# A change to a kernel

A Trainium2 kernel in Tile for eight cores. Each change is traced through the code before it is run; then its result is given, and at the end why.

## The inputs

From the reference program:

~~~python
kernel_name = 'mk_macaron_d1_jaxref_r8_8325b7'
~~~

The reference program's inputs, by name, type and shape, before any split over the cores:

~~~text
L0_attn_x: bfloat16 [32, 256, 128]
L0_attn_A_log: bfloat16 [128, 16]
L0_attn_B_param: bfloat16 [128, 16]
L0_attn_C_param: bfloat16 [128, 16]
L0_attn_log_dt: bfloat16 [128]
L0_attn_in_w: bfloat16 [256, 128]
L0_attn_in_b: bfloat16 [256]
L0_attn_out_w: bfloat16 [128, 128]
L0_attn_out_b: bfloat16 [128]
L0_attn_ln_g: bfloat16 [128]
L0_attn_ln_b: bfloat16 [128]
L0_ffn_gamma_x: bfloat16 [128]
L0_ffn_gamma_slot: bfloat16 [128]
L0_ffn_slot_embeds: bfloat16 [8, 64, 128]
L0_ffn_w1: bfloat16 [128, 512]
L0_ffn_w2: bfloat16 [512, 128]
~~~

## The kernel

This version passes the check below.

~~~python
import concourse.bass as bass
from concourse import mybir
BF = mybir.dt.bfloat16
F32 = mybir.dt.float32
ALU = mybir.AluOpType
ACTF = mybir.ActivationFunctionType
AX = mybir.AxisListType
ET = mybir.EngineType
NSEQ = 4
EPS = 1e-5
SHARD = ("core_a", "core_b", "hbm")
ORDER = """
k0 sq0 sq1 st.0.0 st.0.1 gv ag.0.0 ag.0.1 se0.0 ba.0.0.P st.0.3 sp.0 ba.0.1.V se0.1 st.0.2 pw.0.0 se.0 k1 ag.0.2 k2c
wm.22 stt.0 sp.1 ag.0.3 k2 nx.0.0.V sT.0 pw.0.1 k2a k2d se.1 wm.2 tr.0.0 p1 k2b k2e xT.0.0.A ba.0.2.P ba.0.3.V nb.0.1
stt.1 k3 pw.0.2 L1.0.0.0 pw.0.3 M1.0.0.0 sT.1 wm.1 k4 nx.0.1.A p3 L1.0.0.1 k5 L2.0.0.0 L2.0.0.1 M1.0.0.1 tr.0.1
M2.0.0.1 xT.0.1.A D1.0.0 wm.2 L1.0.1.0 M2.0.0.0 L1.0.1.1 A2.0.0.1 M1.0.1.0 L2.0.1.0 D2.0.0 E1.0.0.1 A2.0.0.0 M1.0.1.1
A1.0.0.0 E1.0.0.0 A1.0.0.1 M2.0.1.0 L2.0.1.1 E2.0.0.0 D1.0.1 M2.0.1.1 E2.0.0.1 SL.0.0.0 A2.0.1.0 p2 SL.0.0.1 D2.0.1
E1.0.1.0 A2.0.1.1 A1.0.1.0 RC.0.0.0 E1.0.1.1 RC.0.0.1 A1.0.1.1 nx.0.3.V SL.0.1.0 SN.0.0.0.A SN.0.0.1.V tr.0.3 SL.0.1.1
nx.0.2.V E2.0.1.0 TQ.0.0 xT.0.3.V E2.0.1.1 tr.0.2 RC.0.1.1 RC.0.1.0 L1.0.3.0 ST.0.0.V SN.0.1.1.A L1.0.3.1 SN.0.1.0.V
UP.0.0.2 M1.0.3.0 xT.0.2.A UP.0.0.3 GE.0.0.2 TQ.0.1 M1.0.3.1 UP.0.0.1 L2.0.3.0 ST.0.1.V L2.0.3.1 D1.0.3 M2.0.3.0
GE.0.0.1 M2.0.3.1 UP.0.1.3 A2.0.3.0 GE.0.0.3 UP.0.1.1 D2.0.3 GE.0.1.3 A2.0.3.1 UP.0.1.2 GE.0.1.1 A1.0.3.0 UP.0.1.0
GE.0.1.2 A1.0.3.1 UP.0.0.0 GE.0.1.0 GE.0.0.0 L1.0.2.0 DN.0.1.0 E2.0.3.1 M1.0.2.0 DN.0.0.0 L1.0.2.1 DN.0.0.1 M1.0.2.1
DN.0.1.1 DN.0.0.2 DN.0.1.2 E1.0.3.0 D1.0.2 DN.0.0.3 E2.0.3.0 L2.0.2.0 PR.0.0.0.V DN.0.1.3 E1.0.3.1 PR.0.0.1.V L2.0.2.1
CB.0.0.0 PR.0.1.1.V PR.0.1.0.A SL.0.3.0 M2.0.2.1 CB.0.0.1 SL.0.3.1 M2.0.2.0 CB.0.1.0 A2.0.2.1 RC.0.3.1 rd.0.0 D2.0.2
RC.0.3.0 A2.0.2.0 SN.0.3.1.V SN.0.3.0.A CB.0.1.1 CX.0.0 A1.0.2.0 E1.0.2.1 TQ.0.3 rd.0.1 s1.0 E1.0.2.0 A1.0.2.1
ST.0.3.V E2.0.2.0 sa.0 SL.0.2.0 CX.0.1 sb.0.P UP.0.3.0 E2.0.2.1 s2.0 SL.0.2.1 r1.0.V s1.1 GE.0.3.0 UP.0.3.3 UP.0.3.1
r2.0 RC.0.2.1 RC.0.2.0 sa.1 UP.0.3.2 SN.0.2.0.V SN.0.2.1.V sb.1.V s3.0.V TQ.0.2 s2.1 GE.0.3.1 DN.0.3.0 r1.1.V ST.0.2.V
s4.0 GE.0.3.2 r2.1 s3.1.V DN.0.3.1 GE.0.3.3 UP.0.2.1 s5.0.V UP.0.2.2 GE.0.2.1 rb.1.0 UP.0.2.0 rb.1.1 rb.0.0 rb.0.1
UP.0.2.3 GE.0.2.2 s4.1 DN.0.3.2 GE.0.2.3 s5.1.V s6.0 GE.0.2.0 DN.0.3.3 sz.0 s7.0.A PR.0.3.0.V DN.0.2.0 r3.1.1.A
PR.0.3.1.V s6.1 r3.1.0.A DN.0.2.1 s7.1.V s8.0 sz.1 r3.0.0.A DN.0.2.2 s9.0 SU.0 CB.0.3.0 s8.1 r3.0.1.A DN.0.2.3 s9.1
CB.0.3.1 PR.0.2.0.A PR.0.2.1.V oa.0 rd.0.3 oa.1 CX.0.3 CB.0.2.0 CV.0.0 s1.3 CB.0.2.1 CV.0.1 sa.3 rd.0.2 sb.3.V r1.3.V
CV.0.2 CX.0.2 s2.3 YS.0.0.A CV.0.3 s1.2 r2.3 YS.0.1.A sn.3 sa.2 s3.3.A SY.0 sb.2.V r1.2.V rb.3.0 rb.3.1 s2.2 r3.3.0.A
wm.5 s4.3 r2.2 r3.3.1.A s3.2.V s5.3.A wm.1 ty.0 r3.2.0.P oa.3 yg.0 s4.2 oo.0 r3.2.1.P s6.3 s5.2.A tc.0 ty.1 sz.3
s7.3.A x2.0.V s6.2 s8.3 yg.1 oa.2 st.1.0 s7.2.A sz.2 s9.3 oo.1 SU.1 s8.2 ag.1.0 tc.1 ba.1.0.P s9.2 pw.1.0 x2.1.P
nb.1.0 nx.1.0.A wm.7 CV.1.0 st.1.1 CV.1.1 tr.1.0 ag.1.1 CV.1.2 YS.1.0.A ba.1.1.P xT.1.0.A pw.1.1 CV.1.3 L1.1.0.0
YS.1.1.A L1.1.0.1 nb.1.1 M1.1.0.0 L2.1.0.0 nx.1.1.A SY.1 L2.1.0.1 M1.1.0.1 tr.1.1 M2.1.0.1 D1.1.0 xT.1.1.A ty.2
M2.1.0.0 ty.3 A2.1.0.1 yg.2 A2.1.0.0 D2.1.0 E1.1.0.1 yg.3 oo.2 oo.3 A1.1.0.1 tc.2 A1.1.0.0 tc.3 x2.2.P L1.1.1.0
L1.1.1.1 M1.1.1.0 L2.1.1.0 E1.1.0.0 x2.3.P L2.1.1.1 M1.1.1.1 E2.1.0.0 SL.1.0.0 E2.1.0.1 SL.1.0.1 M2.1.1.1 D1.1.1
RC.1.0.0 RC.1.0.1 M2.1.1.0 A2.1.1.1 SN.1.0.1.A SN.1.0.0.V E1.1.1.1 A2.1.1.0 D2.1.1 st.1.2 TQ.1.0 E1.1.1.0 st.1.3
A1.1.1.1 A1.1.1.0 ST.1.0.A ag.1.2 ag.1.3 SL.1.1.0 ba.1.2.P E2.1.1.1 ba.1.3.P SL.1.1.1 pw.1.2 UP.1.0.3 E2.1.1.0
RC.1.1.1 UP.1.0.1 RC.1.1.0 SN.1.1.1.V pw.1.3 GE.1.0.3 UP.1.0.0 SN.1.1.0.V UP.1.0.2 nx.1.2.V nx.1.3.P TQ.1.1 ST.1.1.V
tr.1.2 xT.1.2.V GE.1.0.1 UP.1.1.3 UP.1.1.2 GE.1.0.0 L1.1.2.0 L1.1.2.1 GE.1.0.2 M1.1.2.0 L2.1.2.0 L2.1.2.1 GE.1.1.2
M2.1.2.0 UP.1.1.1 GE.1.1.3 tr.1.3 DN.1.0.0 M2.1.2.1 GE.1.1.1 DN.1.0.1 M1.1.2.1 DN.1.0.2 xT.1.3.A D2.1.2 UP.1.1.0
DN.1.0.3 D1.1.2 GE.1.1.0 A1.1.2.1 PR.1.0.0.V A1.1.2.0 E2.1.2.1 PR.1.0.1.V DN.1.1.0 A2.1.2.0 A2.1.2.1 DN.1.1.1 L1.1.3.0
L1.1.3.1 M1.1.3.0 E1.1.2.0 DN.1.1.2 L2.1.3.0 E2.1.2.0 M1.1.3.1 DN.1.1.3 SL.1.2.0 E1.1.2.1 M2.1.3.0 L2.1.3.1 D1.1.3
PR.1.1.1.A CB.1.0.0 PR.1.1.0.A M2.1.3.1 SL.1.2.1 CB.1.1.0 RC.1.2.1 RC.1.2.0 D2.1.3 A2.1.3.1 SN.1.2.1.A SN.1.2.0.V
CB.1.1.1 A1.1.3.0 E1.1.3.1 rd.1.1 TQ.1.2 CX.1.1 E2.1.3.0 A2.1.3.0 A1.1.3.1 ST.1.2.V E1.1.3.0 BC.1 CB.1.0.1 UP.1.2.0
E2.1.3.1 rd.1.0 UP.1.2.2 CX.1.0 UP.1.2.3 GE.1.2.0 UP.1.2.1 SL.1.3.0 BC.0 SL.1.3.1 RC.1.3.1 RC.1.3.0 SN.1.3.1.V
GE.1.2.1 DN.1.2.0 SN.1.3.0.V GE.1.2.2 DN.1.2.1 TQ.1.3 GE.1.2.3 DN.1.2.2 ST.1.3.V DN.1.2.3 UP.1.3.2 PR.1.2.0.A
PR.1.2.1.V UP.1.3.0 GE.1.3.2 UP.1.3.1 CB.1.2.0 GE.1.3.0 UP.1.3.3 CB.1.2.1 GE.1.3.1 DN.1.3.0 rd.1.2 GE.1.3.3 DN.1.3.1
CX.1.2 DN.1.3.2 DN.1.3.3 BC.2 PR.1.3.0.A PR.1.3.1.V CB.1.3.0 CB.1.3.1 rd.1.3 CX.1.3 BC.3
""".split()
def input_shard_spec():
    return {
        "L0_attn_x": (SHARD, None, None),
        "L0_attn_A_log": (SHARD, None),
        "L0_attn_B_param": (SHARD, None),
        "L0_attn_C_param": (SHARD, None),
        "L0_attn_log_dt": (SHARD,),
    }
class Seq:
    pass
def kernel(tc, ins, outs):
    nc = tc.nc
    out = outs[0]
    V, S, G, T = nc.vector, nc.scalar, nc.gpsimd, nc.tensor
    kpad = nc.dram_tensor("kpad", [16, 512], BF)
    with (
        tc.sbuf_pool(name="const", bufs=1) as cp,
        tc.sbuf_pool(name="seq", bufs=4) as sp,
        tc.psum_pool(name="psb", bufs=8) as pb,
    ):
        us = [cp.tile([128, 512], BF, name=f"us{p}") for p in range(2)]
        ur = [cp.tile([128, 8, 64], BF, name=f"ur{p}") for p in range(2)]
        yr = [cp.tile([128, 8, 64], BF, name=f"yr{p}") for p in range(2)]
        every = [cp.tile([128, 8, 256], BF, name=f"every{b}") for b in range(NSEQ)]
        with tc.collective(
            replica_groups=[list(range(8))],
            shared_outs=[t[:] for t in ur + yr + every],
            sems=12,
        ) as cc:
            x_in = ins["L0_attn_x"]
            xall = cp.tile([128, NSEQ, 2, 128], BF, name="xall")
            xb = [xall[:, b] for b in range(NSEQ)]
            seb = cp.tile([128, 4, 128], BF, name="seb")
            vecs = cp.tile([128, 4], BF, name="vecs")
            par = cp.tile([128, 3, 2], BF, name="par")
            ldt = cp.tile([128, 2], BF, name="ldt")
            w1b = cp.tile([128, 512], BF, name="w1b")
            w2b = cp.tile([128, 4, 128], BF, name="w2b")
            inw = cp.tile([128, 2, 128], BF, name="inw")
            outw = cp.tile([128, 128], BF, name="outw")
            bzm = cp.tile([128, 256], BF, name="bzm")
            obm = cp.tile([128, 128], BF, name="obm")
            def load_vec(i, nm):
                nc.sync.dma_start(out=vecs[:, i : i + 1], in_=ins[nm][:].rearrange("(p o) -> p o", o=1))
            with tc.manual_schedule(engines={ET.SP}):
                nc.scalar.dma_start(out=xall[:, 0], in_=x_in[0].rearrange("(p g) d -> p g d", g=2))
                nc.sync.dma_start(
                    out=seb[:], in_=ins["L0_ffn_slot_embeds"][:, :, :].rearrange("(q e) t d -> (e t) q d", e=2)
                )
                nc.sync.dma_start(out=xall[:, 1:], in_=x_in[1:].rearrange("b (p g) d -> p b g d", g=2))
                load_vec(0, "L0_ffn_gamma_x")
                load_vec(1, "L0_ffn_gamma_slot")
                for i, nm in enumerate(["L0_attn_A_log", "L0_attn_B_param", "L0_attn_C_param"]):
                    nc.sync.dma_start(out=par[:, i], in_=ins[nm][:, :].rearrange("(j d) n -> (d n) j", j=2))
                for j in range(2):
                    nc.sync.dma_start(
                        out=ldt[:, j : j + 1], in_=bass.AP(ins["L0_attn_log_dt"], 8 * j, [[1, 8], [0, 16], [1, 1]])
                    )
                nc.sync.dma_start(out=inw[:], in_=ins["L0_attn_in_w"][:, :].rearrange("(q p) d -> p q d", p=128))
                nc.sync.dma_start(out=outw[:], in_=ins["L0_attn_out_w"][:, :])
                load_vec(2, "L0_attn_ln_g")
                load_vec(3, "L0_attn_ln_b")
                nc.sync.dma_start(out=w1b[:], in_=ins["L0_ffn_w1"][:, :])
                nc.sync.dma_start(out=w2b[:], in_=ins["L0_ffn_w2"][:, :].rearrange("(q p) d -> p q d", p=128))
            ones = cp.tile([128, 512], BF, name="ones")
            V.memset(ones[:], 1.0)
            mhalf = cp.tile([128, 4], F32, name="mhalf")
            V.memset(mhalf[:], -0.5)
            sqd = cp.tile([128, 128], BF, name="sqd")
            sqv = cp.tile([128, 128], BF, name="sqv")
            S.activation(sqd[:, 0:1], ones[:, 0:1], ACTF.Exp)
            ident = cp.tile([128, 128], BF, name="ident")
            flip = cp.tile([128, 128], BF, name="flip")
            zero_reg = G.to_reg(0.0)
            xh = [cp.tile([128, 2, 129], BF, name=f"xh{b}") for b in range(NSEQ)]
            pr = [cp.tile([128, 4, 129], BF, name=f"pr{b}") for b in range(NSEQ)]
            with tc.manual_schedule(engines={ET.Pool}):
                G.affine_select(
                    out=ident[:], in_=ones[:, 0:128], pattern=[[-1, 128]], compare_op=ALU.is_equal,
                    fill=zero_reg, base=0, channel_multiplier=1,
                )
                for t in xh + pr:
                    G.memset(t[:, :, 128:129], 1.0)
                G.memset(bzm[:], 0.0)
                G.memset(obm[:], 0.0)
                G.affine_select(
                    out=flip[:], in_=ones[:, 0:128], pattern=[[1, 128]], compare_op=ALU.is_equal,
                    fill=zero_reg, base=-127, channel_multiplier=1,
                )
            nc.sync.dma_start(out=bzm[0:1, :], in_=ins["L0_attn_in_b"][:].rearrange("(o d) -> o d", o=1))
            nc.sync.dma_start(out=obm[0:1, :], in_=ins["L0_attn_out_b"][:].rearrange("(o d) -> o d", o=1))
            vf = cp.tile([128, 4], F32, name="vf")
            gxs = cp.tile([128, 1], F32, name="gxs")
            gx, gs, lng, lnb = (vf[:, i : i + 1] for i in range(4))
            seT = cp.tile([128, 512], BF, name="seT")
            w1s = cp.tile([128, 512], BF, name="w1s")
            w2h = cp.tile([128, 4, 128], BF, name="w2h")
            ssum = cp.tile([128, 4], F32, name="ssum")
            sbase = cp.tile([128, 4], F32, name="sbase")
            srs = cp.tile([128, 4], F32, name="srs")
            sen = cp.tile([128, 4, 128], BF, name="sen")
            toe = cp.tile([128, 16, 2, 129], BF, name="toe")
            ks = cp.tile([16, 2, 256], BF, name="ks")
            pw = cp.tile([128, 2, 256], BF, name="pw")
            dcb = cp.tile([128, 2, 16], BF, name="dcb")
            tl = cp.tile([128, 2, 128], F32, name="tl")
            sel = cp.tile([128, 2, 16], BF, name="sel")
            sel2 = cp.tile([128, 2, 16], BF, name="sel2")
            dt = cp.tile([128, 2], F32, name="dt")
            la = cp.tile([128, 2], F32, name="la")
            cb = cp.tile([128, 2], F32, name="cb")
            inT = cp.tile([128, 256], BF, name="inT")
            owT = cp.tile([128, 128], BF, name="owT")
            bb = cp.tile([128, 256], BF, name="bb")
            x1 = [cp.tile([128, 2, 128], F32, name=f"x1_{b}") for b in range(NSEQ)]
            x2 = [cp.tile([128, 2, 128], F32, name=f"x2_{b}") for b in range(NSEQ)]
            res = [cp.tile([128, 2, 128], BF, name=f"res_{b}") for b in range(NSEQ)]
            gT = cp.tile([128, NSEQ, 256], BF, name="gT")
            Q = {(f, b): Seq() for f in range(2) for b in range(NSEQ)}
            SQ = [Seq() for _ in range(NSEQ)]
            PQ = [Seq() for _ in range(2)]
            g = Seq()
            g.r = [Seq() for _ in range(NSEQ)]
            xs = [xb, x2]
            def bank(shape, dtype, nm):
                return pb.tile(shape, dtype, tag="b", name=nm)
            def copy(e, o, i):
                if e == "A":
                    S.copy(o, i)
                else:
                    V.tensor_copy(o, i)
            def eng(e):
                return G if e == "P" else V
            def stats(q, x):
                q.st = sp.tile([128, 2, 6], F32, tag="st", name="st")
                for h in range(2):
                    V.bn_stats(q.st[:, h], x[:, h])
            def aggr(q):
                q.mv = sp.tile([128, 2, 2], F32, tag="mv", name="mv")
                for h in range(2):
                    V.bn_aggr(q.mv[:, h], q.st[:, h])
            def normed(e, dst, x, q, hs=(0, 1)):
                for h in hs:
                    if e == "A":
                        S.activation(dst[:, h, 0:128], x[:, h], ACTF.Identity, bias=q.nb[:, h : h + 1],
                                     scale=q.rs[:, h : h + 1])
                    else:
                        (V if e == "V" else G).tensor_scalar(
                            dst[:, h, 0:128], x[:, h], q.mv[:, h, 0:1], q.rs[:, h : h + 1], ALU.subtract, ALU.mult
                        )
            def negmean(q, tag):
                q.nb = sp.tile([128, 2], F32, tag=tag, name=tag)
                V.scalar_tensor_tensor(q.nb[:], q.mv[:, :, 0], -1.0, q.rs[:], op0=ALU.mult, op1=ALU.mult)
            class Blocks:
                def wm(k):
                    w = bank([128, 256], F32, "wm")
                    for _ in range(k):
                        T.matmul(w[:], lhsT=ones[:, 0:128], rhs=ones[:, 0:256], start=True, stop=True)
                def sq0():
                    for q in range(2):
                        S.activation(sqd[:], seb[:, q], ACTF.Square, accum_out=ssum[:, q : q + 1])
                def sq1():
                    for q in range(2, 4):
                        V.scalar_tensor_tensor(sqv[:], seb[:, q], 1.0, seb[:, q], op0=ALU.mult, op1=ALU.mult,
                                               accum_out=ssum[:, q : q + 1])
                def se0(i):
                    V.tensor_scalar(sbase[:, 2 * i : 2 * i + 2], ssum[:, 2 * i : 2 * i + 2], 1e-24, 1.0 / 128.0,
                                    ALU.max, ALU.mult)
                def sp(i):
                    G.tensor_tensor(srs[:, 2 * i : 2 * i + 2], sbase[:, 2 * i : 2 * i + 2], mhalf[:, 0:2], ALU.pow)
                def se(i):
                    for q in (2 * i, 2 * i + 1):
                        V.tensor_scalar(sen[:, q], seb[:, q], srs[:, q : q + 1], None, ALU.mult)
                def stt(i):
                    if i == 0:
                        g.tp = bank([128, 512], BF, "tpS")
                    for q in (2 * i, 2 * i + 1):
                        T.transpose(g.tp[:, q * 128 : (q + 1) * 128], sen[:, q, :], ident[:])
                def gv():
                    V.tensor_copy(vf[:, 0:2], vecs[:, 0:2])
                    V.tensor_mul(gxs[:], gx, gs)
                def sT(i):
                    S.activation(seT[:, i * 256 : (i + 1) * 256], g.tp[:, i * 256 : (i + 1) * 256], ACTF.Copy,
                                 scale=gxs[:])
                def k0():
                    G.iota(tl[:], pattern=[[1, 2], [2, 128]], base=0, channel_multiplier=0,
                           allow_small_or_imprecise_dtypes=True)
                    G.affine_select(
                        out=sel[:], in_=ones[:, 0:32].rearrange("p (j d) -> p j d", j=2), pattern=[[128, 2], [-16, 16]],
                        compare_op=ALU.is_ge, fill=zero_reg, base=0, channel_multiplier=1,
                    )
                    G.affine_select(
                        out=sel2[:], in_=sel[:], pattern=[[-128, 2], [16, 16]],
                        compare_op=ALU.is_ge, fill=zero_reg, base=15, channel_multiplier=-1,
                    )
                    G.memset(ks[:, :, 0:128], 0.0)
                def k1():
                    S.activation(la[:], par[:, 0], ACTF.Exp)
                    S.activation(dt[:], ldt[:], ACTF.Exp)
                def k2():
                    V.tensor_scalar(dt[:], dt[:], 1e-4, 1.0, ALU.max, ALU.min)
                def k2a():
                    V.scalar_tensor_tensor(la[:], la[:], -1.0, dt[:], op0=ALU.mult, op1=ALU.mult)
                def k2b():
                    V.tensor_scalar(la[:], la[:], -18.420680743952367, -1e-8, ALU.max, ALU.min)
                def k2c():
                    V.tensor_mul(cb[:], par[:, 1], par[:, 2])
                def k2d():
                    V.tensor_mul(cb[:], cb[:], dt[:])
                def k2e():
                    V.tensor_tensor(dcb[:], sel2[:], cb[:].unsqueeze(2).to_broadcast([128, 2, 16]), ALU.mult)
                def k3():
                    for j in range(2):
                        S.activation(pw[:, j], tl[:].rearrange("p g m -> p (g m)"), ACTF.Exp, scale=la[:, j : j + 1])
                def k4():
                    g.kp = bank([16, 2, 128], F32, "kp")
                    for j in range(2):
                        T.matmul(g.kp[:].rearrange("p g m -> p (g m)"), lhsT=dcb[:, j], rhs=pw[:, j], start=(j == 0),
                                 stop=(j == 1))
                def k5():
                    V.tensor_copy(ks[:, :, 128:256], g.kp[:])
                    nc.sync.dma_start(out=kpad[:, :], in_=ks[:].rearrange("p g m -> p (g m)"))
                    nc.sync.dma_start(out=toe[:], in_=bass.AP(kpad, 0, [[1, 128], [512, 16], [256, 2], [1, 129]]))
                def p1():
                    g.t2 = bank([128, 512], BF, "t2")
                    for q in range(2):
                        T.transpose(g.t2[:, q * 128 : (q + 1) * 128], inw[:, q], ident[:])
                    T.transpose(g.t2[:, 256:384], outw[:], ident[:])
                def p2():
                    V.tensor_copy(vf[:, 2:4], vecs[:, 2:4])
                    V.tensor_scalar(inT[:], g.t2[:, 0:256], lng, None, ALU.mult)
                    V.scalar_tensor_tensor(bb[:], g.t2[:, 0:256], lnb, bzm[:], op0=ALU.mult, op1=ALU.add)
                    V.tensor_scalar(owT[:], g.t2[:, 256:384], 0.5, None, ALU.mult)
                def p3():
                    V.tensor_scalar(w2h[:], w2b[:], 0.5, None, ALU.mult)
                    V.tensor_scalar(w1s[:], w1b[:], gx, None, ALU.mult)
                def st(f, b):
                    stats(Q[f, b], xs[f][b])
                def ag(f, b):
                    aggr(Q[f, b])
                def ba(f, b, e):
                    q = Q[f, b]
                    q.base = sp.tile([128, 2], F32, tag="base", name="base")
                    eng(e).tensor_scalar(q.base[:], q.mv[:, :, 1], 7.8125e-32, None, ALU.max)
                def pw(f, b):
                    q = Q[f, b]
                    q.rs = sp.tile([128, 2], F32, tag="rs", name="rs")
                    G.tensor_tensor(q.rs[:], q.base[:], mhalf[:, 0:2], ALU.pow)
                def nb(f, b):
                    negmean(Q[f, b], "nb")
                def nx(f, b, e):
                    q = Q[f, b]
                    x = xs[f][b]
                    q.xh = xh[b]
                    normed(e, q.xh, x, q)
                def tr(f, b):
                    q = Q[f, b]
                    q.tp = bank([128, 256], BF, "tp")
                    for h in range(2):
                        T.transpose(q.tp[:, h * 128 : (h + 1) * 128], q.xh[:, h, 0:128], ident[:])
                def xT(f, b, e):
                    q = Q[f, b]
                    q.xT = sp.tile([128, 256], BF, tag="xT", name="xT")
                    copy(e, q.xT[:], q.tp[:])
                def L1(f, b, i):
                    q = Q[f, b]
                    if i == 0:
                        q.l1, q.l2 = [None, None], [None, None]
                    q.l1[i] = bank([128, 2, 256], F32, f"l1_{i}")
                    for j in range(2):
                        k = 2 * i + j
                        T.matmul(q.l1[i][:, j], lhsT=seT[:, k * 128 : (k + 1) * 128], rhs=q.xT[:], start=(j == 0),
                                 stop=False, skip_group_check=True)
                def L2(f, b, h):
                    q = Q[f, b]
                    q.l2[h] = bank([128, 512], F32, f"l2_{h}")
                    T.matmul(q.l2[h][:], lhsT=q.xT[:, h * 128 : (h + 1) * 128], rhs=seT[:], start=True, stop=False,
                             skip_group_check=True)
                def M1(f, b, i):
                    q = Q[f, b]
                    if not hasattr(q, "ncm"):
                        q.ncm = sp.tile([128, 4], F32, tag="ncm", name="ncm")
                    V.tensor_reduce(q.ncm[:, 2 * i : 2 * i + 2], q.l1[i][:], axis=AX.X, op=ALU.max, negate=True)
                def M2(f, b, h):
                    q = Q[f, b]
                    if not hasattr(q, "nrm"):
                        q.nrm = sp.tile([128, 2], F32, tag="nrm", name="nrm")
                    V.tensor_reduce(q.nrm[:, h : h + 1], q.l2[h][:], axis=AX.X, op=ALU.max, negate=True)
                def D1(f, b):
                    q = Q[f, b]
                    q.dcm = sp.tile([128, 4, 128], BF, tag="dcm", name="dcm")
                    G.affine_select(
                        out=q.dcm[:], in_=q.ncm[:].unsqueeze(2).to_broadcast([128, 4, 128]), pattern=[[0, 4], [-1, 128]],
                        compare_op=ALU.is_equal, fill=zero_reg, base=0, channel_multiplier=1,
                    )
                def D2(f, b):
                    q = Q[f, b]
                    q.drm = sp.tile([128, 2, 128], BF, tag="drm", name="drm")
                    G.affine_select(
                        out=q.drm[:], in_=q.nrm[:].unsqueeze(2).to_broadcast([128, 2, 128]), pattern=[[0, 2], [-1, 128]],
                        compare_op=ALU.is_equal, fill=zero_reg, base=0, channel_multiplier=1,
                    )
                def A2(f, b, h):
                    q = Q[f, b]
                    T.matmul(q.l2[h][:], lhsT=ones[:, 0:128], rhs=q.dcm[:].rearrange("p q j -> p (q j)"), start=False,
                             stop=True, skip_group_check=True)
                def A1(f, b, i):
                    q = Q[f, b]
                    for j in range(2):
                        T.matmul(q.l1[i][:, j], lhsT=ones[:, 0:128], rhs=q.drm[:].rearrange("p q j -> p (q j)"),
                                 start=False, stop=(j == 1), skip_group_check=True)
                def E1(f, b, h):
                    q = Q[f, b]
                    if not hasattr(q, "e1"):
                        q.e1 = sp.tile([128, 2, 512], BF, tag="e1", name="e1")
                    S.activation(q.e1[:, h], q.l2[h][:], ACTF.Exp)
                def E2(f, b, i):
                    q = Q[f, b]
                    if not hasattr(q, "e2"):
                        q.e2 = sp.tile([128, 4, 256], BF, tag="e2", name="e2")
                    S.activation(q.e2[:, 2 * i : 2 * i + 2], q.l1[i][:], ACTF.Exp)
                def SL(f, b, h):
                    q = Q[f, b]
                    if h == 0:
                        q.sl = [bank([128, 2, 256], F32, f"sl_{i}") for i in range(2)]
                    for k in range(4):
                        T.matmul(q.sl[k // 2][:, k % 2, 0:129], lhsT=q.e1[:, h, k * 128 : (k + 1) * 128], rhs=q.xh[:, h],
                                 start=(h == 0 and k % 2 == 0), stop=(h == 1), skip_group_check=True)
                def RC(f, b, i):
                    q = Q[f, b]
                    if not hasattr(q, "rc"):
                        q.rc = sp.tile([128, 4], F32, tag="rc", name="rc")
                        q.sln = sp.tile([128, 4, 128], BF, tag="sln", name="sln")
                    V.reciprocal(q.rc[:, 2 * i : 2 * i + 2], q.sl[i][:, :, 128])
                def SN(f, b, i, e):
                    q = Q[f, b]
                    if e == "V":
                        V.tensor_tensor(
                            q.sln[:, 2 * i : 2 * i + 2], q.sl[i][:, :, 0:128],
                            q.rc[:, 2 * i : 2 * i + 2].unsqueeze(2).to_broadcast([128, 2, 128]), ALU.mult,
                        )
                    else:
                        for j in range(2):
                            k = 2 * i + j
                            S.activation(q.sln[:, k], q.sl[i][:, j, 0:128], ACTF.Copy, scale=q.rc[:, k : k + 1])
                def TQ(f, b):
                    q = Q[f, b]
                    q.tq = bank([128, 512], BF, "tq")
                    for i in range(4):
                        T.transpose(q.tq[:, i * 128 : (i + 1) * 128], q.sln[:, i], ident[:])
                def ST(f, b, e):
                    q = Q[f, b]
                    q.slT = sp.tile([128, 512], BF, tag="slT", name="slT")
                    copy(e, q.slT[:], q.tq[:])
                def UP(f, b, m):
                    q = Q[f, b]
                    if not hasattr(q, "hp"):
                        q.hp = [None] * 4
                    q.hp[m] = bank([128, 512], F32, f"hp{m}")
                    T.matmul(q.hp[m][:], lhsT=w1s[:, m * 128 : (m + 1) * 128], rhs=q.slT[:], start=True, stop=True)
                def GE(f, b, m):
                    q = Q[f, b]
                    if not hasattr(q, "hs"):
                        q.hs = sp.tile([128, 4, 512], BF, tag="hs", name="hs")
                    S.activation(q.hs[:, m], q.hp[m][:], ACTF.Gelu)
                def DN(f, b, m):
                    q = Q[f, b]
                    if m == 0:
                        q.pp = bank([128, 4, 128], F32, "pp")
                    for i in range(4):
                        T.matmul(q.pp[:, i], lhsT=q.hs[:, m, i * 128 : (i + 1) * 128], rhs=w2h[:, m],
                                 start=(m == 0 and i == 0), stop=(m == 3), skip_group_check=True)
                def PR(f, b, i, e):
                    copy(e, pr[b][:, 2 * i : 2 * i + 2, 0:128], Q[f, b].pp[:, 2 * i : 2 * i + 2])
                def CB(f, b, i):
                    q = Q[f, b]
                    if i == 0:
                        q.op = bank([128, 2, 129], F32, "op")
                    for k in (2 * i, 2 * i + 1):
                        for h in range(2):
                            T.matmul(q.op[:, h], lhsT=q.e2[:, k, h * 128 : (h + 1) * 128], rhs=pr[b][:, k],
                                     start=(k == 0 and h == 0), stop=(k == 3), skip_group_check=True)
                def rd(f, b):
                    q = Q[f, b]
                    q.rd = sp.tile([128, 2], F32, tag="rd", name="rd")
                    V.reciprocal(q.rd[:], q.op[:, :, 128])
                def CX(f, b):
                    q = Q[f, b]
                    if f == 0:
                        dst = x1[b]
                    else:
                        dst = q.y = sp.tile([128, 2, 128], BF, tag="y", name="y")
                    for h in range(2):
                        V.scalar_tensor_tensor(
                            dst[:, h], q.op[:, h, 0:128], q.rd[:, h : h + 1], xs[f][b][:, h], op0=ALU.mult, op1=ALU.add
                        )
                def BC(b):
                    o = out.rearrange("(r b) (p g) d -> b p r (g d)", b=NSEQ, g=2)[b]
                    for z in range(2):
                        e = every[b][64 * z : 64 * z + 64]
                        cc.remote_dma_broadcast_einops(
                            e, Q[1, b].y[64 * z : 64 * z + 64].rearrange("p h d -> p (h d)"),
                            remote_sem=cc.sems[4 + 2 * b + z], repeat="R p f -> S p R f",
                        )
                        cc.wait_inc(cc.sems[4 + 2 * b + z], 16, acquire=[e])
                        nc.sync.dma_start(out=o[64 * z : 64 * z + 64], in_=e)
                def s1(b):
                    stats(SQ[b], x1[b])
                def sa(b):
                    aggr(SQ[b])
                def sb(b, e):
                    q = SQ[b]
                    q.b1 = sp.tile([128, 2], F32, tag="base2", name="base2")
                    eng(e).tensor_scalar(q.b1[:], q.mv[:, :, 1], 1.0 + EPS, EPS * EPS, ALU.mult, ALU.add)
                def r1(b, e):
                    q = SQ[b]
                    q.b0 = sp.tile([128, 2], F32, tag="base3", name="base3")
                    eng(e).tensor_scalar(q.b0[:], q.mv[:, :, 1], EPS, None, ALU.add)
                def s2(b):
                    q = SQ[b]
                    q.rs = sp.tile([128, 2], F32, tag="rs2", name="rs2")
                    G.tensor_tensor(q.rs[:], q.b1[:], mhalf[:, 0:2], ALU.pow)
                def sn(b):
                    negmean(SQ[b], "nb2")
                def s3(b, e):
                    q = SQ[b]
                    q.xn = sp.tile([128, 2, 128], BF, tag="xn", name="xn")
                    normed(e, q.xn, x1[b], q)
                def s4(b):
                    q = SQ[b]
                    q.tp = bank([128, 512], BF, "st")
                    for h in range(2):
                        T.transpose(q.tp[:, 256 + h * 128 : 256 + (h + 1) * 128], q.xn[:, h], flip[:])
                    for h in range(2):
                        T.transpose(q.tp[:, h * 128 : (h + 1) * 128], q.xn[:, h], ident[:])
                def s5(b, e):
                    q = SQ[b]
                    q.xT = sp.tile([128, 512], BF, tag="xnT", name="xnT")
                    copy(e, q.xT[:], q.tp[:])
                def s6(b):
                    q = SQ[b]
                    q.uz = bank([128, 2, 256], F32, "uz")
                    for h in range(2):
                        T.matmul(q.uz[:, 0, h * 128 : (h + 1) * 128], lhsT=q.xT[:, 256 + h * 128 : 256 + (h + 1) * 128],
                                 rhs=inT[:, 0:128], start=True, stop=False)
                        T.matmul(q.uz[:, 0, h * 128 : (h + 1) * 128], lhsT=ones[:, 0:128], rhs=bb[:, 0:128],
                                 start=False, stop=True)
                def sz(b):
                    q = SQ[b]
                    T.matmul(q.uz[:, 1], lhsT=inT[:, 128:256], rhs=q.xT[:, 0:256], start=True, stop=False)
                    T.matmul(q.uz[:, 1], lhsT=bb[:, 128:256], rhs=ones[:, 0:256], start=False, stop=True)
                def s7(b, e):
                    copy(e, us[b // 2][:].rearrange("p (d h b) -> b p h d", h=2, b=2)[b % 2],
                         SQ[b].uz[:, 0].rearrange("p (h d) -> p h d", h=2))
                def s8(b):
                    q = SQ[b]
                    q.th = sp.tile([128, 256], F32, tag="th", name="th")
                    S.activation(q.th[:], q.uz[:, 1], ACTF.Tanh, scale=0.5)
                def s9(b):
                    q = SQ[b]
                    V.scalar_tensor_tensor(gT[:, b], q.th[:], 1.0, q.uz[:, 1], op0=ALU.add, op1=ALU.mult)
                def r2(b):
                    q = SQ[b]
                    g.r[b].mv = q.mv
                    g.r[b].rs = sp.tile([128, 2], F32, tag="rs3", name="rs3")
                    G.tensor_tensor(g.r[b].rs[:], q.b0[:], mhalf[:, 0:2], ALU.pow)
                def rb(b, h):
                    if not hasattr(g.r[b], "nb"):
                        negmean(g.r[b], "nb3")
                def r3(b, h, e):
                    normed(e, res[b], x1[b], g.r[b], (h,))
                def SU(p):
                    cc.remote_dma_broadcast_einops(
                        ur[p][:], us[p][:], remote_sem=cc.sems[p], rearrange="R p (S f) -> S p R f", sizes={"S": 8}
                    )
                    cc.wait_inc(cc.sems[p], 16, acquire=[ur[p][:]])
                def CV(p, c):
                    q = PQ[p]
                    if c == 0:
                        q.yp = bank([128, 16, 2, 16], F32, "yp")
                    u = ur[p][:].rearrange("p r (d h b) -> p d h r b", h=2, b=2)
                    for d in range(4 * c, 4 * c + 4):
                        T.matmul(q.yp[:, d], lhsT=toe[:, d, 0, 1:129], rhs=u[:, d], start=True, stop=False,
                                 skip_group_check=True)
                        for h in range(2):
                            T.matmul(q.yp[:, d, 1 - h], lhsT=toe[:, d, 1, 1 - h : 129 - h], rhs=u[:, d, h], start=False,
                                     stop=(h == 1), skip_group_check=True)
                def YS(p, k, e):
                    q = PQ[p]
                    if not hasattr(q, "ys"):
                        q.ys = sp.tile([128, 512], BF, tag="ys", name="ys")
                    dst = q.ys[:].rearrange("p (r d h b) -> p d h r b", r=8, h=2, b=2)[:, 8 * k : 8 * k + 8]
                    src = q.yp[:, 8 * k : 8 * k + 8]
                    copy(e, dst.rearrange("p d h r b -> p (d h) r b"),
                         src.rearrange("p d h (r b) -> p (d h) r b", b=2))
                def SY(p):
                    cc.remote_dma_broadcast_einops(
                        yr[p][:], PQ[p].ys[:], remote_sem=cc.sems[2 + p], rearrange="R p (S f) -> S p R f",
                        sizes={"S": 8},
                    )
                    cc.wait_inc(cc.sems[2 + p], 16, acquire=[yr[p][:]])
                def ty(b):
                    q = SQ[b]
                    q.ty = bank([128, 256], BF, "ty")
                    y = yr[b // 2][:].rearrange("p r (d h b) -> h b p (r d)", h=2, b=2)
                    for h in range(2):
                        T.transpose(q.ty[:, h * 128 : (h + 1) * 128], y[h, b % 2], ident[:])
                def yg(b):
                    q = SQ[b]
                    q.yg = sp.tile([128, 256], BF, tag="yg", name="yg")
                    V.tensor_tensor(q.yg[:], q.ty[:], gT[:, b], ALU.mult)
                def oa(b):
                    q = SQ[b]
                    q.oo = bank([128, 2, 128], F32, "oo")
                    for h in range(2):
                        T.matmul(q.oo[:, h], lhsT=ident[:], rhs=res[b][:, h], start=(h == 0), stop=False,
                                 skip_group_check=True)
                        T.matmul(q.oo[:, h], lhsT=ones[:, 0:128], rhs=obm[:], start=False, stop=False,
                                 skip_group_check=True)
                def oo(b):
                    q = SQ[b]
                    for h in range(2):
                        T.matmul(q.oo[:, h], lhsT=q.yg[:, h * 128 : (h + 1) * 128], rhs=owT[:], start=False,
                                 stop=(h == 1), skip_group_check=True)
                def tc(b):
                    q = SQ[b]
                    q.t = sp.tile([128, 2, 128], F32, tag="t", name="t")
                    V.tensor_scalar(q.t[:], q.oo[:], -10.0, 10.0, ALU.max, ALU.min)
                def x2(b, e):
                    (G if e == "P" else V).tensor_tensor(x2[b][:], SQ[b].t[:], x1[b][:], ALU.add)
            with tc.manual_schedule():
                for tok in ORDER:
                    n, *args = tok.split(".")
                    getattr(Blocks, n)(*[int(a) if a.isdigit() else a for a in args])
~~~

## The check

Each version is built for the chip and then run in the instruction-level simulator with its race detector on. The run must end, and the outputs must be finite and agree with the reference within bounds. A version can fail by a data race, a semaphore race, a deadlock, NaN or inf, wrong values, a read of memory that it has not written, or a refusal by the build. The simulator fills memory that was never written with NaN and refuses most reads of bytes that still belong to an earlier tile. Tile gives a tile its slot at its first write; tiles of one tag take their slots in the order in which the code first writes them, while other ready work may be reordered; a deadlock over slots is found when the kernel is built.

## Change 1, to the kernel above

~~~diff
--- before.py
+++ after.py
@@ -1,5 +1,6 @@
 import concourse.bass as bass
 from concourse import mybir
+from concourse.replica_groups import get_cc_xor_peer_info
 BF = mybir.dt.bfloat16
 F32 = mybir.dt.float32
 ALU = mybir.AluOpType
@@ -77,7 +78,7 @@
         with tc.collective(
             replica_groups=[list(range(8))],
             shared_outs=[t[:] for t in ur + yr + every],
-            sems=12,
+            sems=8,
         ) as cc:
             x_in = ins["L0_attn_x"]
             xall = cp.tile([128, NSEQ, 2, 128], BF, name="xall")
@@ -447,15 +448,24 @@
                             dst[:, h], q.op[:, h, 0:128], q.rd[:, h : h + 1], xs[f][b][:, h], op0=ALU.mult, op1=ALU.add
                         )
                 def BC(b):
-                    o = out.rearrange("(r b) (p g) d -> b p r (g d)", b=NSEQ, g=2)[b]
-                    for z in range(2):
-                        e = every[b][64 * z : 64 * z + 64]
-                        cc.remote_dma_broadcast_einops(
-                            e, Q[1, b].y[64 * z : 64 * z + 64].rearrange("p h d -> p (h d)"),
-                            remote_sem=cc.sems[4 + 2 * b + z], repeat="R p f -> S p R f",
+                    y = Q[1, b].y[:].rearrange("p h d -> p (h d)")
+                    sem = cc.sems[4 + b]
+                    for arm in tc.SwitchCoreId([ET.Pool], n=128):
+                        rank = arm.logical % 8
+                        to0 = get_cc_xor_peer_info(arm.logical, rank, node_id_4=arm.node_id_4)
+                        cc.remote_dma(
+                            every[b][:, rank, :], y, remote_sem=sem, pid=to0.peer_pid, routing_id=to0.peer_routing_id,
+                            dma_engine_mask=to0.peer_dma_mask,
                         )
-                        cc.wait_inc(cc.sems[4 + 2 * b + z], 16, acquire=[e])
-                        nc.sync.dma_start(out=o[64 * z : 64 * z + 64], in_=e)
+                        if rank == 0:
+                            total = sum(
+                                get_cc_xor_peer_info(arm.logical + r, r, node_id_4=arm.node_id_4).peer_dma_mask.bit_count()
+                                for r in range(8)
+                            )
+                            cc.wait_inc(sem, total, acquire=[every[b][:]])
+                    nc.sync.dma_start(
+                        out=out.rearrange("(r b) (p g) d -> b p r (g d)", b=NSEQ, g=2)[b], in_=every[b][:]
+                    )
                 def s1(b):
                     stats(SQ[b], x1[b])
                 def sa(b):
~~~

### Trace

1. The hunks, in order.
   - Import: adds `get_cc_xor_peer_info`, used only in `BC`.
   - `sems=12` becomes `sems=8`: the collective's semaphore list.
   - `BC`: the two 64-partition broadcasts, their two waits on `cc.sems[4 + 2 * b + z]` and their two half stores are removed. Added are a switch over 128 core ids on Pool, one `cc.remote_dma` per arm from `y` into `every[b][:, rank, :]`, a `wait_inc` only where `rank == 0`, and one full store of `every[b]` from SP. Touched: `every[0..3]`, `y`, semaphores 4 to 7, `out`.

2. Semaphore indices. `SU` uses `cc.sems[p]`, which is 0 and 1. `SY` uses `cc.sems[2 + p]`, which is 2 and 3. The new `BC` uses `cc.sems[4 + b]`, which is 4, 5, 6 and 7 for b = 0 to 3. The largest index is 7 and the list has 8 entries. Each semaphore serves one exchange, so no later transfer can fill an earlier wait.

3. Names. `BC` reads `tc.SwitchCoreId`, while `class Blocks` also defines `def tc(b)`. Does the method see the wrong `tc`? A function body inside a class does not look up class names, so `tc` is the argument of `kernel(tc, ins, outs)`. The local `y` comes from `Q[1, b].y`, set in `CX` by `dst = q.y = sp.tile(...)` when f is 1. In `ORDER`, `CX.1.1` precedes `BC.1`, `CX.1.0` precedes `BC.0`, and `CX.1.2` and `CX.1.3` precede theirs. Every source is written first.

4. Shapes and the output view. `y` is [128, 2, 128] bf16 flattened to [128, 256]. `every[b][:, rank, :]` is [128, 256] bf16 from a [128, 8, 256] tile. The store takes [128, 8, 256] into `out.rearrange("(r b) (p g) d -> b p r (g d)", ...)[b]`, which is p = 128, r = 8, g·d = 256. These agree. `every` is named in `shared_outs`, so the destination is a declared shared buffer. Source and destination share a dtype, and neither lies in PSUM.

5. Who receives. Take one group with logical ids 0 to 7.
   - Arm 0: `rank = 0`, the xor offset is 0, and the peer is core 0 itself. Core 0 writes its own `every[b][:, 0, :]`.
   - Arm 3: the offset is 3, and 3 xor 3 is 0. Core 3 writes core 0's `every[b][:, 3, :]`.
   - Arm 7: 7 xor 7 is 0. Core 7 writes core 0's slot 7.
   - Arms 8 to 127 repeat this for other groups: logical 11 has rank 3, and 11 xor 3 is 8, its group's first core.

   By the helper's name and the variable `to0`, every transfer goes to the first core. Eight disjoint slots of 256 columns fill core 0's `every[b]`. No arm sends to cores 1 to 7.

6. The count. The removed code waited for 16 from eight senders. The new total sums `get_cc_xor_peer_info(arm.logical + r, r, ...).peer_dma_mask.bit_count()` for r = 0 to 7. On the receiving arm `arm.logical` is the first core, so term r is built from the same arguments as sender r's `to0`, apart from the `node_id_4` of the receiver's arm, and the eight cores are one group. If each engine in the mask posts one, the wait needs all of them. The Trainium skill says each participating engine's last descriptor is a strongly ordered +1 to the semaphore, landing only after that engine's data. The full total therefore covers all eight blocks on core 0. How `remote_dma` counts a mask is not shown in the printed code.

7. Can the Pool wait on core 0 hang the group? Core 0's own send precedes its wait. After `BC.1`, `ORDER` has UP, GE, DN, PR (A or V), CB, rd, CX, SL, RC, SN, TQ and ST tokens, none of which issues Pool work. Cores 1 to 7 have no wait in this block, so each reaches its send without needing core 0 again after `SY`. No cycle forms.

8. The removed waits. Previously every core ran `cc.wait_inc(..., 16, acquire=[e])` before reading `e`, and the broadcast filled `every[b]` on every core. Now the only wait is under `if rank == 0`. On core 0 the following `nc.sync.dma_start(... in_=every[b][:])` has `every[b][:]` acquired. Which stores execute on the other cores?

9. The store stands after the `for arm` loop, outside both the arm and `if rank == 0`. It is on SP, while the switch names only `[ET.Pool]`. So it runs on all eight cores for b = 1, 0, 2 and 3. On core 3, for example, arm 3 writes only into core 0's buffer. Core 3's own `every[1]` has received nothing.

10. Does anything else write `every` locally? Its lines are the allocation, `shared_outs`, and `BC`. There is no memset and no local copy into it on cores 1 to 7. The whole [128, 8, 256] tile there, 4096 bytes per partition, is unwritten when SP reads it, for all four b. It is a `const` tile with its own name, so no earlier data stands in for it. The simulator's fill is NaN, and the store copies that into `out` on seven cores.

11. Could those seven outputs go unexamined? `input_shard_spec` names only inputs, and no printed line says that the output counts on core 0 alone. Even in that case, the seven cores still execute a read of memory never written, which the check lists as a failure. Whether the checker notices it there is not shown.

12. Sender side. `y` has tag `y` with bufs=4 and four first writes, so no slot is reused under an outgoing transfer. Two cores never write the same slot of core 0, and `every` is written once per b. No race appears there.

13. Weighing. Semaphore indices, shapes, total and Pool order hold as far as printed. The unconditional SP store on cores 1 to 7 reads four `every` tiles that nothing on those cores fills, on every schedule. NaN in those outputs would be its consequence. The forecast is a read of never-written memory. The main doubt is whether outputs of cores other than the first are judged.

Verdict before the run: it reads memory that it has not written, or goes out of bounds (chance of passing: 40 in 100).

### Result

The version read memory that it had not written, or went out of bounds.

~~~text
concourse.bass_interp.WorkerFailure: Worker process crashed during simulation: 2 (exit code 1), 3 (exit code 1), 4 (exit code 1), 5 (exit code 1), 6 (exit code 1), 7 (exit code 1), 8 (exit code 1)
Worker 2 raised RuntimeError: Attempt to read data for sbuf tensor every1_110 (id: 13) accessed memory that's uninitialized
(The other workers' errors are in this exception's `raised`, and on stderr.)
~~~

## Trying a fix

Step 9 found it: on seven cores the unconditional store reads a buffer that nobody fills. The message's `every1_110` is `every[1]`, read by `BC.1`, the first `BC` token; workers 2 to 8 are the seven non-first cores. The store belongs in the `rank == 0` branch.

~~~diff
--- before.py
+++ after.py
@@ -464,7 +464,7 @@
                             )
                             cc.wait_inc(sem, total, acquire=[every[b][:]])
-                    nc.sync.dma_start(
-                        out=out.rearrange("(r b) (p g) d -> b p r (g d)", b=NSEQ, g=2)[b], in_=every[b][:]
-                    )
+                            nc.gpsimd.dma_start(
+                                out=out.rearrange("(r b) (p g) d -> b p r (g d)", b=NSEQ, g=2)[b], in_=every[b][:]
+                            )
                 def s1(b):
                     stats(SQ[b], x1[b])
~~~

Only the receiving core now reads `every[b]`, and the read follows that arm's announced total. The store is issued from Pool, the engine the switch names; no other Pool work follows `BC.1` except later `BC` tokens, so no cycle forms. The chief risk is that the other cores leave `out` unwritten: if the comparison covers them, NaN shows. The printed code does not settle that, so the odds are moderately good. Chance of passing: 62 in 100.

The patched version passed the check.

The run confirms that a store run only where the blocks land passes, though the patched version was not run on a chip. The patch cures the fault and keeps the gather to the first core. It gives up the store on the other seven cores, whose `out` stays unwritten, and issues the remaining one from Pool in place of SP; that move was not tested alone. No other printed store reads `every`.

## Why change 1 failed

The check refuses a DMA's read of SBUF that was never written, also on a core other than the first, as the message shows. A count says nothing of a core that no block is sent to: there the join pads it, and a count met by padding brings no data. Before the change the broadcast filled `every` on all eight cores ahead of each store.

On a chip (not run) the same store would probably copy leftover bytes on those seven cores, leaving core 0's result alone.

The trace in hindsight. The forecast was right; steps 9 and 10 decided it, from the store outside the arms and the lack of any local write.

Step 7 is false where it speaks of the "Pool wait on core 0": `wait_inc` executes nothing by default. Its token list after `BC.1`, "none of which issues Pool work", leaves out `E2.1.3.1`, which is ScalarE work, and `BC.0`, `BC.2` and `BC.3`, whose sends are on Pool; no cycle forms regardless. Its "Cores 1 to 7 have no wait in this block" and step 8's "the only wait is under `if rank == 0`" are false as well: the store after the join waits on every core, and on cores 1 to 7 the padding meets its count. Step 10 is false at "the store copies that into `out`": the read itself was refused. For the same reason step 13's "NaN in those outputs would be its consequence" did not come about.

The message settles step 11's last doubt: the read is noticed on the other cores. The patched version writes `out` only on the first core of a group and passes, so the other cores' outputs are not judged against the reference. Step 6's mask count rested on no printed line, and step 5 took the target from the helper's name; the pass fits both.

To carry over. When a broadcast becomes a gather to one core, check that every remaining read of the destination runs only where the data arrives, or that the other cores have written those bytes first.
